# A change to a kernel

A Trainium2 kernel in raw Bass. Each change is traced through the code before it is run; then its result is given, and at the end why.

## The inputs

The reference program's inputs, by name, type and shape:

~~~text
x: float32 [4, 256, 256]
ctx_1024: float32 [4, 4096, 256]
mask_Bx1xSxS2_if1: int32 [4, 1, 256, 4096]
L0_xattn_Wv: float32 [16, 16]
L0_xattn_Wk: float32 [16, 16]
L0_xattn_Wq: float32 [16, 16]
L0_xattn_Wo: float32 [256, 256]
L0_xattn_bo: float32 [256]
L0_attn_Wq: float32 [256, 256]
L0_attn_bq: float32 [256]
L0_attn_Wk: float32 [256, 256]
L0_attn_bk: float32 [256]
L0_attn_Wv: float32 [256, 256]
L0_attn_bv: float32 [256]
L0_attn_Wo: float32 [256, 256]
L0_attn_bo: float32 [256]
L0_ffn_Wg: float32 [256, 8]
L0_ffn_We: float32 [256, 256]
L0_ffn_be: float32 [256]
L1_xattn_w_q: float32 [256, 256]
L1_xattn_w_k: float32 [256, 256]
L1_xattn_w_v: float32 [256, 256]
L1_attn_norm_w: float32 [256]
L1_attn_norm_b: float32 [256]
L1_attn_fwd_in_proj_w: float32 [512, 128]
L1_attn_fwd_conv_w: float32 [256, 1, 4]
L1_attn_fwd_conv_b: float32 [256]
L1_attn_fwd_x_proj_w: float32 [40, 256]
L1_attn_fwd_dt_proj_w: float32 [256, 8]
L1_attn_fwd_dt_proj_b: float32 [256]
L1_attn_fwd_A_log: float32 [256, 16]
L1_attn_fwd_D: float32 [256]
L1_attn_fwd_out_proj_w: float32 [128, 256]
L1_attn_bwd_in_proj_w: float32 [512, 128]
L1_attn_bwd_conv_w: float32 [256, 1, 4]
L1_attn_bwd_conv_b: float32 [256]
L1_attn_bwd_x_proj_w: float32 [40, 256]
L1_attn_bwd_dt_proj_w: float32 [256, 8]
L1_attn_bwd_dt_proj_b: float32 [256]
L1_attn_bwd_A_log: float32 [256, 16]
L1_attn_bwd_D: float32 [256]
L1_attn_bwd_out_proj_w: float32 [128, 256]
L1_ffn_tile_sigs: float32 [8, 256]
L1_ffn_W: float32 [8, 256, 256]
L1_ffn_b: float32 [8, 256]
~~~

## The kernel

This version passes the check below. Parts that the changes do not touch are left out, as marked.

~~~python
from contextlib import ExitStack
import concourse.bass as bass
from concourse import mybir
ALU = mybir.AluOpType
ACT = mybir.ActivationFunctionType
AX = mybir.AxisListType
F32 = mybir.dt.float32
BF16 = mybir.dt.bfloat16
I32 = mybir.dt.int32
U32 = mybir.dt.uint32
P = 128
B, S, E, SK = 4, 256, 256, 4096
H, D = 16, 16
T = S // P
ROWS = B * T
C = E // P
KT = SK // P
HG = 4
# ... lines 19 to 27 left out
LOW = -3.0e38
EPS = 1e-5
TOPK = 64
EX = 8
CAP = 4 * 256 // EX
VP = D + 1
class Chain:
    def __init__(self, eng, sem):
        self.eng, self.sem, self.n = eng, sem, 0
    def hold(self):
        self.n += 1
        self.eng.sem_inc(self.sem, 1)
    def restart(self):
        self.hold()
        self.eng.sem_clear(self.sem)
        self.n = 0
    def __call__(self, ins):
        self.n += 1
        ins.then_inc(self.sem, 1)
        self.eng.wait_ge(self.sem, self.n)
def row_tile(X, t):
    return X[:, bass.ds(t, 1), :].rearrange("p a d -> p (a d)")
# ... lines 50 to 56 left out
    sb = lambda name, shape, dt=F32: ctx.enter_context(nc.sbuf_tensor(f"{stage}_{name}", shape, dt))
    def sem(name):
        sems.append(nc.alloc_semaphore(f"{stage}_{name}"))
        return sems[-1]
    return ctx, sb, sem
def prepare(nc, a, X, ps, ident, identb, W2, qmax, qscratch):
    ctx, sb, sem = scope(nc, "prepare")
    with ctx:
# ... lines 65 to 69 left out
        bo = sb("bo", [P, E])
        stats = sb("stats", [P, 6])
        mv = sb("mv", [P, 2])
        ve = sb("ve", [P, 1])
        rstd = sb("rstd", [P, 1])
        mhalf = sb("mhalf", [P, 1])
        xn = sb("xn", [P, E])
        xnT = sb("xnT", [P, C, P])
        qrest = sb("qrest", [P, C, P])
        qparts = sb("qparts", [P, 3, C, ROWS, P], BF16)
        x_loaded, w_loaded, zeroed = sem("x_loaded"), sem("w_loaded"), sem("zeroed")
        m_made, m_copied, m_placed = sem("m_made"), sem("m_copied"), sem("m_placed")
        v_placed, w2_made, ident_ready = sem("v_placed"), sem("w2_made"), sem("ident_ready")
        var_ready, rstd_ready, xn_ready = sem("var_ready"), sem("rstd_ready"), sem("xn_ready")
        xn_turned, xnT_ready, q_ready, q_split = sem("xn_turned"), sem("xnT_ready"), sem("q_ready"), sem("q_split")
        q_stored, dve_step, pool_step = sem("q_stored"), sem("dve_step"), sem("pool_step")
# ... lines 86 to 144 left out
        def _(dve):
# ... lines 146 to 151 left out
            with dve.Fori(0, ROWS) as t:
                step.restart()
                x_t = row_tile(X, t)
# ... lines 155 to 172 left out
def cross_attention(nc, a, X, ps, ident, identb, W2, qmax, qscratch):
    ctx, sb, sem = scope(nc, "cross")
    with ctx:
# ... lines 176 to 189 left out
        recip = sb("recip", [P, T, HG])
# ... lines 191 to 200 left out
        bounds_ready, general_ready, pool_step = sem("bounds_ready"), sem("general_ready"), sem("pool_step")
# ... lines 202 to 204 left out
        scores_ready, exp_done, pv_done = sem("scores_ready"), sem("exp_done"), sem("pv_done")
        acc_copied, acc_turned, heads_ready = sem("acc_copied"), sem("acc_turned"), sem("heads_ready")
        heads_turned, headsT_ready, proj_ready, x_added = (
            sem("heads_turned"), sem("headsT_ready"), sem("proj_ready"), sem("x_added"))
        passed = [sem(f"passed_{e}") for e in ("act", "pe", "sp", "pool")]
        dve_step, ones_ready = sem("dve_step"), sem("ones_ready")
# ... lines 211 to 216 left out
        TURN, HEADS, PROJECT = 6, 10, 14
        block = ctx.enter_context(nc.Block())
        @block.sync
        def _(sp):
            sp.dma_start(stage[:], a["ctxT"][0]).then_inc(ctx_loaded, 16)
            with sp.Fori(0, B) as b:
                with sp.Fori(0, C) as c:
# ... lines 224 to 228 left out
                    for g in range(GC):
# ... lines 230 to 234 left out
                        for n in range(NB):
                            src = qscratch[n, bass.ds(b, 1), bass.ds(c, 1), g * HG * D:(g + 1) * HG * D, :]
# ... lines 237 to 272 left out
        def _(act):
            def exps(n, k, m):
                act.wait_ge(scores_ready, n * KT + k + 1)
                act.wait_ge(pv_done, n * KT + (FIRST[m % RING] if m < RING else m + 1))
                act.activation(probs[m % RING][:], slot(m).rearrange("p a (h q) -> p (a h) q", h=2), ACT.Exp,
                               scale=1.0 / 16.0).then_inc(exp_done, 1)
# ... lines 279 to 315 left out
        def _(pe):
            def turn(n, i):
# ... lines 318 to 328 left out
            def project(i, c):
                pe.wait_ge(headsT_ready, i + 1)
                pe.sem_inc(passed[1], 1)
                for t in range(T):
                    mm = pe.matmul(ps[:, 7, t * E:(t + 1) * E], headsT[:, t * P:(t + 1) * P],
                                   W2[:, bass.ds(c, 1), :].rearrange("p a n -> p (a n)"), start=True, stop=True)
                mm.then_inc(proj_ready, 1)
            def scores(g, k, m, rows, last):
                for j in range(HG):
                    mm = pe.matmul(slot(m)[:, j // 2, (j % 2) * S:(j % 2 + 1) * S], kstack[g][0:rows, j, k * P:(k + 1) * P],
                                   qstack[g][0:rows, j, :], start=(j % 2 == 0), stop=last, skip_group_check=True)
                return mm
# ... lines 341 to 357 left out
            def general_half(b2, i, c):
# ... lines 359 to 362 left out
                for g in range(GC):
# ... lines 364 to 382 left out
                    pe.wait_ge(heads_ready, n + 1)
                    pe.wait_ge(x_added, i + 1)
# ... lines 385 to 410 left out
            def plain_half(i, c):
# ... lines 412 to 414 left out
                for m in range(GC * KT + 2):
                    g, k = m // KT, m % KT
                    if m < GC * KT:
# ... lines 418 to 420 left out
                        scores(g, k, m, KR, True).then_inc(scores_ready, 1)
# ... lines 422 to 436 left out
            pe.sem_inc(pv_done, RING)
# ... lines 438 to 440 left out
            with pe.Fori(0, B // 2) as bb:
                with pe.Fori(0, 2) as b2:
                    with pe.Fori(0, C) as c:
                        i = (bb * 2 + b2) * C + c
                        pe.wait_ge(general_ready, i + 1)
                        pe.sem_inc(passed[1], 1)
# ... lines 447 to 456 left out
        def _(dve):
# ... lines 458 to 481 left out
            def divide(n, g):
                dve.wait_ge(acc_turned, n + 2)
                turned = ps[:, 7, 0:S].rearrange("p (t j v) -> p t j v", t=T, j=HG)
                step(dve.reciprocal(recip[:], turned[:, :, :, D]))
                dve.tensor_tensor(heads[:, :, g * HG * D:(g + 1) * HG * D].rearrange("p t (j d) -> p t j d", d=D), turned[:, :, :, 0:D],
                                  recip[:].unsqueeze(3).to_broadcast([P, T, HG, D]), ALU.mult).then_inc(heads_ready, 1)
            def add(i, tile):
                dve.wait_ge(proj_ready, i + 1)
                step.hold()
                for t in range(T):
                    x_t = row_tile(X, tile + t)
                    ins = dve.tensor_tensor(x_t, x_t, ps[:, 7, t * E:(t + 1) * E], ALU.add)
                    if t < T - 1:
                        step(ins)
                ins.then_inc(x_added, 1)
            def reduce_natural(n):
# ... lines 498 to 502 left out
                step(dve.tensor_scalar(rest[:, 0, :], shift[:], -1.0, None, ALU.mult))
                step(dve.tensor_copy(shiftp[:, :, 0], rest[:, 0, :]))
                step(dve.tensor_tensor(rest[:, 1, :], rest[:, 0, :], shiftp[:, :, 0], ALU.subtract))
                step(dve.tensor_copy(shiftp[:, :, 1], rest[:, 1, :]))
                dve.tensor_tensor(shiftp[:, :, 2], rest[:, 1, :], shiftp[:, :, 1], ALU.subtract).then_inc(shift_ready, 1)
            def maxima_of(n, way):
                step.hold()
                with dve.If(way == 1):
# ... lines 511 to 513 left out
                with dve.Else():
                    dve.sem_inc(natural_reduced, NAT)
                    dve.sem_inc(shift_ready, 1)
                    dve.sem_inc(dve_step, used)
            for i in range(GC):
                dve.memset(values[i][:], 1.0).then_inc(dve_step, 1)
                dve.memset(kstack[i][96:128, :, :], 1.0).then_inc(ones_ready, 1)
            dve.memset(bounds[:, 2:3], 0.0).then_inc(dve_step, 1)
# ... lines 522 to 525 left out
            dve.sem_inc(heads_ready, 1)
            dve.sem_inc(x_added, 1)
            dve.wait_ge(dve_step, 3)
# ... lines 529 to 532 left out
                    place_mask(t, piece, t * PIECES + piece)
            split(0)
            with dve.Fori(0, B // 2) as bb:
                with dve.Fori(0, 2) as b2:
                    with dve.Fori(0, C) as c:
                        b = bb * 2 + b2
                        i = b * C + c
                        n = i * GC
                        step.restart()
                        dve.wait_ge(general_ready, i + 1)
                        step.hold()
                        way = dve.value_load(general[0:1, 0:1])
                        dve.sem_inc(way_read, 1)
                        with dve.If(i > 0):
                            divide(n - 1, GC - 1)
                            add(i - 1, (b + c + B - 1) % B * T)
                            step.restart()
                        with dve.Else():
                            step.restart()
                        place_values(n + 1, 1)
                        maxima_of(n, way)
                        step.restart()
                        with dve.If(b < B - 1):
                            for piece in range(PIECES):
                                place_mask((1 - b2) * T + c, piece, (T + i) * PIECES + piece)
                            step.restart()
                        with dve.Else():
                            step.restart()
                        dve.wait_ge(stack_loaded[1], (i + 1) * (16 * PER))
                        step.hold()
                        with dve.If(i < B * C - 1):
                            split(i + 1)
                            step.restart()
                        with dve.Else():
                            step.restart()
                        divide(n, 0)
                        dve.wait_ge(heads_ready, n + 2)
                        step.restart()
                        with dve.If(i < B * C - 1):
                            place_values(n + 2, 0)
                            step.restart()
                        with dve.Else():
                            step.restart()
                        maxima_of(n + 1, way)
            divide(B * H // HG - 1, GC - 1)
            add(B * C - 1, ROWS - T)
            dve.wait_ge(x_added, B * C + 1)
def self_attention(nc, a, X, ps, ident):
    ctx, sb, sem = scope(nc, "self")
    with ctx:
        wqT = sb("wqT", [P, C, HG, HG, 32])
        wkT = sb("wkT", [P, C, HG, HG, 32])
        wvT = sb("wvT", [P, C, E])
        woT = sb("woT", [P, C, E])
        bq = sb("bq", [P, HG])
        bk = sb("bk", [P, HG])
        bv = sb("bv", [P, E])
        bo = sb("bo", [P, E])
        stats = sb("stats", [P, T, 6])
        mv = sb("mv", [P, T, 2])
        ve = sb("ve", [P, T])
        rstd = sb("rstd", [P, T])
# ... lines 595 to 605 stand in the diff
        nmax = sb("nmax", [P, 2])
# ... lines 607 to 612 stand in the diff
        w_loaded, w_zeroed, mhalf_ready = sem("w_loaded"), sem("w_zeroed"), sem("mhalf_ready")
# ... lines 614 to 631 stand in the diff
            sp.wait_ge(w_zeroed, 4)
            for w, name in ((wqT, "wq1T"), (wkT, "wk1T")):
                for c in range(C):
                    sp.dma_start(w[:, c, :, :, 0:D].rearrange("p g j d -> p (g j) d"),
                                 a[name][c * P:(c + 1) * P, :].rearrange("p (h d) -> p h d", d=D)).then_inc(w_loaded, 16)
            for w, name in ((wvT, "wv1T"), (woT, "wo1T")):
                sp.dma_start(w[:], a[name].rearrange("(c p) n -> p c n", p=P)).then_inc(w_loaded, 16)
            for w, name in ((bv, "bv1"), (bo, "bo1")):
                sp.dma_start(w[:], a[name].partition_broadcast(P)).then_inc(w_loaded, 16)
            for w, name in ((bq, "bq1"), (bk, "bk1")):
                for j in range(HG):
# ... lines 643 to 833 stand in the diff
        self.ve, self.rstd, self.mhalf = sb("ve", [P, T]), sb("rstd", [P, T]), sb("mhalf", [P, T])
        self.xn, self.xnT, self.bank = sb("xn", [P, T, E]), sb("xnT", [P, C, S]), bank
        self.var_ready, self.rstd_ready, self.xn_ready = sem("var_ready"), sem("rstd_ready"), sem("xn_ready")
        self.xn_turned, self.xnT_ready = sem("xn_turned"), sem("xnT_ready")
    def vector(self, dve, step, tile, b):
        for t in range(T):
            step(dve.bn_stats(self.stats[:, t], tile(t)))
            step(dve.bn_aggr(self.mv[:, t], self.stats[:, t]))
        dve.tensor_scalar(self.ve[:], self.mv[:, :, 1], EPS, None, ALU.add).then_inc(self.var_ready, 1)
        dve.wait_ge(self.rstd_ready, b + 1)
        for t in range(T):
            step(dve.tensor_scalar(self.xn[:, t], tile(t), self.mv[:, t, 0:1], self.rstd[:, t:t + 1], ALU.subtract, ALU.mult))
        dve.sem_inc(self.xn_ready, 1)
    def gpsimd(self, pool, b):
        pool.wait_ge(self.var_ready, b + 1)
        pool.tensor_tensor(self.rstd[:], self.ve[:], self.mhalf[:], ALU.pow).then_inc(self.rstd_ready, 1)
    def tensor(self, pe, b, ident):
        pe.wait_ge(self.xn_ready, b + 1)
        for c in range(C):
            for t in range(T):
                mm = pe.transpose(self.bank[:, c * S + t * P:c * S + (t + 1) * P], self.xn[:, t, c * P:(c + 1) * P], ident[:])
        mm.then_inc(self.xn_turned, 1)
    def scalar(self, act, b):
        act.wait_ge(self.xn_turned, b + 1)
        act.copy(self.xnT[:], self.bank.rearrange("p (c s) -> p c s", c=C)).then_inc(self.xnT_ready, 1)
def argmax_row(dve, step, lg, best, idx, idxf, oh, count):
    for t in range(T):
        step(dve.max(best[:, t], lg[:, t]))
        step(dve.max_index(idx[:, t], best[:, t], lg[:, t]))
    step(dve.tensor_copy(idxf[:], idx[:, :, 0]))
    for t in range(T):
        step(dve.tensor_scalar(oh[:, t], count[:], idxf[:, t:t + 1], None, ALU.is_equal))
def experts(nc, a, X, ps, ident):
    ctx, sb, sem = scope(nc, "moe")
    with ctx:
        norm = Norm(sb, sem, ps[:, 0, :])
        wg = sb("wg", [P, C, EX])
        we = sb("we", [P, C, E])
        be = sb("be", [P, E])
        count = sb("count", [P, EX])
        upto = sb("upto", [P, P])
        ones = sb("ones", [P, P])
        lg = sb("lg", [P, T, EX])
        best = sb("best", [P, T, 8])
        idx = sb("idx", [P, T, 8], U32)
        idxf = sb("idxf", [P, T])
        oh = sb("oh", [P, T, EX])
        seen = sb("seen", [P, EX])
        nmax = sb("nmax", [P, T])
        ex = sb("ex", [P, T, EX])
        den = sb("den", [P, T])
        gate = sb("gate", [P, T])
        place = sb("place", [P, T, EX])
        rank = sb("rank", [P, T])
        keep = sb("keep", [P, T])
        hb = sb("hb", [P, T, E])
        loaded, consts, consts2 = sem("loaded"), sem("consts"), sem("consts2")
        lg_made, h_made, nmax_ready, den_ready = sem("lg_made"), sem("h_made"), sem("nmax_ready"), sem("den_ready")
        oh_ready, place_made, x_added, dve_step = sem("oh_ready"), sem("place_made"), sem("x_added"), sem("dve_step")
        lgp = ps[:, 1, 0:T * EX].rearrange("p (t e) -> p t e", t=T)
        hp = ps[:, 2, :].rearrange("p (t n) -> p t n", t=T)
        pp = ps[:, 3, 0:T * EX].rearrange("p (t e) -> p t e", t=T)
# ... lines 896 to 902 left out
        def _(pool):
            pool.memset(norm.mhalf[:], -0.5).then_inc(consts, 1)
# ... lines 905 to 914 left out
        def _(act):
            with act.Fori(0, B) as b:
                norm.scalar(act, b)
                act.wait_ge(nmax_ready, b + 1)
                for t in range(T):
                    act.activation(ex[:, t], lg[:, t], ACT.Exp, bias=nmax[:, t:t + 1], accum_out=den[:, t:t + 1]).then_inc(den_ready, 1)
        @block.tensor
        def _(pe):
            pe.wait_ge(loaded, 48)
            pe.wait_ge(consts2, 1)
            with pe.Fori(0, B) as b:
                norm.tensor(pe, b, ident)
                pe.wait_ge(norm.xnT_ready, b + 1)
                for t in range(T):
                    for c in range(C):
                        mm = pe.matmul(lgp[:, t], norm.xnT[:, c, t * P:(t + 1) * P], wg[:, c, :], start=(c == 0), stop=(c == C - 1))
                mm.then_inc(lg_made, 1)
                for t in range(T):
                    for c in range(C):
                        mm = pe.matmul(hp[:, t], norm.xnT[:, c, t * P:(t + 1) * P], we[:, c, :], start=(c == 0), stop=(c == C - 1))
# ... lines 935 to 943 left out
        def _(dve):
            step = Chain(dve, dve_step)
            dve.wait_ge(loaded, 48)
            dve.wait_ge(consts, 5)
            with dve.Fori(0, B) as b:
# ... lines 949 to 955 left out
                dve.tensor_scalar(nmax[:], best[:, :, 0], -1.0, None, ALU.mult).then_inc(nmax_ready, 1)
# ... lines 957 to 967 left out
                for t in range(T):
                    ins = dve.scalar_tensor_tensor(out=tile(t), in0=hb[:, t], scalar=keep[:, t:t + 1], in1=tile(t), op0=ALU.mult, op1=ALU.add)
                    ins.then_inc(x_added, 1)
                dve.wait_ge(x_added, T * b + T)
def context_attention(nc, a, X, ps, ident):
    ctx, sb, sem = scope(nc, "ctx")
    with ctx:
# ... lines 975 to 979 left out
        wvT = sb("wvT", [P, C, E])
        G = sb("G", [P, C, E])
        qT = sb("qT", [P, C, S])
# ... lines 983 to 986 left out
        nmax = sb("nmax", [P, T])
        den = sb("den", [P, T, M])
        recip = sb("recip", [P, T])
        pT = sb("pT", [P, 2, 4 * P])
# ... lines 991 to 995 left out
        q_made, qT_ready, scores_made, scores_copied = sem("q_made"), sem("qT_ready"), sem("scores_made"), sem("scores_copied")
        mx_ready, nmax_ready, exp_ready = sem("mx_ready"), sem("nmax_ready"), sem("exp_ready")
        turned, pT_ready, pv_done, o_ready = sem("turned"), sem("pT_ready"), sem("pv_done"), sem("o_ready")
        o_turned, oT_ready, proj_ready, dve_step = sem("o_turned"), sem("oT_ready"), sem("proj_ready"), sem("dve_step")
        x_added = sem("x_added")
        MC, WC = T * M, T * W
        slot = lambda m: ps[:, 2 * (m % 2):2 * (m % 2) + 2, :]
        turn = lambda w: ps[:, 4 + w % 2, :]
        acc, wide = ps[:, 6, 0:E], ps[:, 7, :]
        block = ctx.enter_context(nc.Block())
        @block.sync
        def _(sp):
            for w, name in ((wq, "wq2"), (wk, "wk2"), (wvT, "wv2T")):
                sp.dma_start(w[:], a[name].rearrange("(c p) n -> p c n", p=P)).then_inc(loaded, 16)
            with sp.Fori(0, B) as b:
                for m in range(M):
                    sp.wait_ge(scores_made, MC * b + M + m + 1)
                    for c in range(C):
                        sp.dma_start(kx[:, m, c, :], a["ctxT"][bass.ds(b * C + c, 1), :, m * MW:(m + 1) * MW].rearrange("a p k -> p (a k)")).then_inc(k_loaded[m], 16)
                for m in range(M):
                    sp.wait_ge(pv_done, WC * b + W + 2 * m + 2)
# ... lines 1017 to 1019 left out
        def _(pool):
            pool.memset(norm.mhalf[:], -0.5).then_inc(consts, 1)
# ... lines 1022 to 1025 left out
        def _(act):
            act.sem_inc(scores_copied, 2)
            act.wait_ge(g_made, 1)
            act.copy(G[:].rearrange("p c n -> p (c n)"), wide).then_inc(g_copied, 1)
            with act.Fori(0, B) as b:
                norm.scalar(act, b)
                act.wait_ge(q_made, b + 1)
                act.copy(qT[:].rearrange("p c s -> p (c s)"), wide).then_inc(qT_ready, 1)
                for t in range(T):
                    for m in range(M):
                        n = (b * T + t) * M + m
                        act.wait_ge(scores_made, MC + n + 1)
                        act.copy(sc[:, t, m * MW:(m + 1) * MW], slot(m).rearrange("p a k -> p (a k)")).then_inc(scores_copied, 1)
                for t in range(T):
                    act.wait_ge(nmax_ready, b * T + t + 1)
                    for m in range(M):
                        part = sc[:, t, m * MW:(m + 1) * MW]
                        act.activation(part, part, ACT.Exp, scale=1.0 / 16.0, bias=nmax[:, t:t + 1], accum_out=den[:, t, m:m + 1]).then_inc(exp_ready, 1)
                act.wait_ge(o_turned, b + 1)
                act.copy(oT[:].rearrange("p c s -> p (c s)"), wide).then_inc(oT_ready, 1)
        @block.tensor
        def _(pe):
            pe.sem_inc(scores_made, MC)
            pe.sem_inc(pv_done, WC)
# ... lines 1050 to 1055 left out
            with pe.Fori(0, B) as b:
                norm.tensor(pe, b, ident)
                pe.wait_ge(norm.xnT_ready, b + 1)
# ... lines 1059 to 1073 left out
                for t in range(T):
                    n = (b * T + t) * W
                    def product(w):
                        if t == 0 and w % 2 == 0:
                            pe.wait_ge(v_loaded[w // 2], 16 * (b + 1))
                        if w == 0:
                            pe.wait_ge(o_ready, b * T + t + 1)
                        pe.wait_ge(pT_ready, n + w + 3)
                        for i in range(4):
                            mm = pe.matmul(acc, pT[:, w % 2, i * P:(i + 1) * P], vx[:, 4 * w + i, :], start=(w == 0 and i == 0), stop=(w == W - 1 and i == 3))
                        mm.then_inc(pv_done, 1)
# ... lines 1085 to 1141 left out
def state_space(nc, a, X, ps, ident):
    ctx, sb, sem = scope(nc, "ssm")
    with ctx:
# ... lines 1145 to 1154 left out
        A = sb("A", [P, 2, C, N_STATE])
# ... lines 1156 to 1178 left out
        dt_made, v_ready, l_ready, dt_ready, diag_ready = sem("dt_made"), sem("v_ready"), sem("l_ready"), sem("dt_ready"), sem("diag_ready")
        act_step, dve_step = sem("act_step"), sem("dve_step")
        b_made, c_made, bu_done, hc_ready, summed = sem("b_made"), sem("c_made"), sem("bu_done"), sem("hc_ready"), sem("summed")
        decay_ready, scanned, gated, out_made, x_added = sem("decay_ready"), sem("scanned"), sem("gated"), sem("out_made"), sem("x_added")
# ... lines 1183 to 1211 left out
        def _(act):
# ... lines 1213 to 1221 left out
            for d in range(2):
# ... lines 1223 to 1247 left out
                def decays(n, last):
                    for j in range(2):
                        act.wait_ge(scanned, d * N_STATE + n + j + 1)
                        for k in range(C):
                            ins = act.activation(decay[j][:, k], dt[:, k], ACT.Exp, scale=A[:, d, k, bass.ds(n + j, 1)])
# ... lines 1253 to 1324 left out
        def _(dve):
# ... lines 1326 to 1336 left out
            with dve.Fori(0, B) as b:
                step.restart()
                tile = lambda t: row_tile(X, b * T + t)
                for k in range(2):
                    src = tile if k == 0 else (lambda t: norm.xn[:, t])
# ... lines 1342 to 1412 left out
def routed(nc, a, X, ps, ident, out):
    ctx, sb, sem = scope(nc, "ffn")
    with ctx:
# ... lines 1416 to 1419 left out
        bias = sb("bias", [EX, E])
        count = sb("count", [P, EX])
        lg = sb("lg", [P, T, EX])
        best = sb("best", [P, T, 8])
# ... lines 1424 to 1430 left out
        y_made, y_used, x_added, stored, dve_step = sem("y_made"), sem("y_used"), sem("x_added"), sem("stored"), sem("dve_step")
# ... lines 1432 to 1519 left out
def program(nc, a, out, qscratch, last=9):
    with ExitStack() as ctx:
        X = ctx.enter_context(nc.sbuf_tensor("X", [P, ROWS, E], F32))
        ident = ctx.enter_context(nc.sbuf_tensor("ident", [P, P], F32))
# ... lines 1524 to 1526 left out
        ps = ctx.enter_context(nc.psum_tensor("ps", [P, 8, 512], F32))
# ... lines 1528 to 1540 left out
        stored = ctx.enter_context(nc.semaphore("stored"))
# ... lines 1542 to 1579 left out
def kernel(**inputs):
# ... lines 1581 to 1586 left out
    qscratch = nc.dram_tensor("qscratch", (NB, B, C, P, S), BF16, kind="Internal").ap()
# ... lines 1588 to 1590 left out
~~~

## The check

Each version is built for the chip and then run in the instruction-level simulator with its race detector on. The run must end, and the outputs must be finite and agree with the reference within bounds. A version can fail by a data race, a semaphore race, a deadlock, NaN or inf, wrong values, a read of memory that it has not written, or a refusal by the build. The simulator fills memory that was never written with NaN and refuses most reads of bytes that still belong to an earlier tile. The race detector takes semaphore waits and drains, with what follows from them, as order. Queue order serves between TensorE's matmuls and transposes, except in the row-tile case below; on another engine it does not order a compute instruction's write after an earlier compute instruction's read, whatever the distance. It also counts as data races, when nothing orders them, two engines on one PSUM bank and 32-partition quadrant, reads included; two matmuls from different row tiles of one tiling mode into one bank and quadrant; and two Pool instructions in which different Q7 cores both read or both write the same 16 partitions, the cores being counted from each operand's start partition. A wait on an engine's compute instruction covers its earlier compute instructions. Most reads of SBUF or PSUM bytes last written under another tensor's name are refused, padding included.

## Change 1, to the kernel above

~~~diff
--- before.py
+++ after.py
@@ -595,11 +595,12 @@
         mhalf = sb("mhalf", [P, T])
         xn = sb("xn", [P, T, E])
         xnT = sb("xnT", [P, C, S])
-        qT = sb("qT", [P, HG, S])
-        kT = sb("kT", [P, HG, S])
-        v = sb("v", [P, T, H, VP])
-        qg = sb("qg", [P, S])
-        kg = sb("kg", [P, HG, S])
+        NG = H // HG
+        qT = sb("qT", [P, 2 * NG, S])
+        kT = sb("kT", [P, 2 * NG, S])
+        v = sb("v", [P, 2 * T, H, VP])
+        qg = sb("qg", [P, 2, S])
+        kg = sb("kg", [P, 2, HG, S])
         s = sb("s", [P, 2, 2, S])
         top = sb("top", [P, 2, TOPK // 8, 8])
         work = sb("work", [P, 2, S])
@@ -607,6 +608,7 @@
         e = sb("e", [P, 2, S])
         pm = sb("pm", [P, 2, S])
         pT = sb("pT", [P, 2, T, P])
+        sums = sb("sums", [P, T, HG, VP])
         recip = sb("recip", [P, T, HG])
         ao = sb("ao", [P, T, E])
         aoT = sb("aoT", [P, C, S])
@@ -614,18 +616,21 @@
         var_ready, rstd_ready, xn_ready = sem("var_ready"), sem("rstd_ready"), sem("xn_ready")
         xn_turned, xnT_ready = sem("xn_turned"), sem("xnT_ready")
         qk_made, qk_copied, v_made, v_ready = sem("qk_made"), sem("qk_copied"), sem("v_made"), sem("v_ready")
-        kg_ready, scores_made, first_max, scores_read = sem("kg_ready"), sem("scores_made"), sem("first_max"), sem("scores_read")
-        scores_copied = sem("scores_copied")
+        kg_ready, scores_made, scores_copied = sem("kg_ready"), sem("scores_made"), sem("scores_copied")
+        first_max, scores_read = sem("first_max"), sem("scores_read")
         nmax_ready, e_ready, pm_ready, pm_turned = sem("nmax_ready"), sem("e_ready"), sem("pm_ready"), sem("pm_turned")
-        pT_ready, pv_done, heads_ready = sem("pT_ready"), sem("pv_done"), sem("heads_ready")
+        pT_ready, pv_done, sums_copied, heads_ready = sem("pT_ready"), sem("pv_done"), sem("sums_copied"), sem("heads_ready")
         ao_turned, aoT_ready, proj_ready, x_added = sem("ao_turned"), sem("aoT_ready"), sem("proj_ready"), sem("x_added")
         dve_step, pool_step = sem("dve_step"), sem("pool_step")
-        passed, passed2 = sem("passed"), sem("passed2")
-        NG = H // HG
-        UNITS = HG * T
-        pair, turn, wide = ps[:, 0, :], ps[:, 1, :], ps[:, 2, :]
-        sums = wide[:, 0:T * HG * VP].rearrange("p (t j v) -> p t j v", t=T, j=HG)
-        unit = lambda u: (2 * (u // 4) + u % 2, u // 2 % 2)
+        passed = [sem(f"passed_{e}") for e in ("act", "pe", "pool")]
+        GP = HG * T // 2
+        NP = NG * GP
+        pair = lambda q: ps[:, q % 2, :]
+        turn, made, qk, vals, turned_x, wide = (ps[:, i, :] for i in range(2, 8))
+        made = made[:, 0:T * HG * VP].rearrange("p (t j v) -> p t j v", t=T, j=HG)
+        where = lambda q: (q // GP, 2 * (q % GP // T), q % T)
+        NORM, TURN_X, QK, V = 2, 3, 4, 8
+        TURN_AO, PROJECT, ADD = 2, 3, 4
         block = ctx.enter_context(nc.Block())
         @block.sync
         def _(sp):
@@ -643,191 +648,298 @@
                     sp.dma_start(w[32 * j:32 * j + D, :], a[name][j]).then_inc(w_loaded, 16)
         @block.gpsimd
         def _(pool):
-            pool.memset(mhalf[:], -0.5).then_inc(mhalf_ready, 1)
+            step = Chain(pool, pool_step)
+            def root(b):
+                pool.wait_ge(var_ready, b + 1)
+                pool.tensor_tensor(rstd[:], ve[:], mhalf[:], ALU.pow).then_inc(rstd_ready, 1)
             for w in (wqT, wkT, bq, bk):
                 pool.memset(w[:], 0.0).then_inc(w_zeroed, 1)
+            pool.memset(mhalf[:], -0.5).then_inc(mhalf_ready, 1)
             pool.memset(kg[:], 0.0).then_inc(mhalf_ready, 1)
-            step = Chain(pool, pool_step)
             pool.wait_ge(mhalf_ready, 2)
+            root(0)
             with pool.Fori(0, B) as b:
-                pool.wait_ge(var_ready, b + 1)
-                pool.tensor_tensor(rstd[:], ve[:], mhalf[:], ALU.pow).then_inc(rstd_ready, 1)
-                pool.wait_ge(qk_copied, 2 * NG * (b + 1))
-                pool.sem_inc(passed2, 1)
-                with pool.Fori(0, NG) as g:
+                for g in range(NG):
+                    if g == NG - 1:
+                        with pool.If(b < B - 1):
+                            root(b + 1)
                     n = b * NG + g
-                    pool.wait_ge(scores_made, n * HG + 1)
+                    pool.wait_ge(qk_copied, 2 * n + 3)
+                    pool.wait_ge(scores_made, n * GP + 1)
                     step.restart()
-                    step(pool.tensor_copy(qg[:], row_tile(qT, g)))
+                    step(pool.tensor_copy(qg[:, g % 2], row_tile(qT, b % 2 * NG + g)))
                     for j in range(HG):
                         rows = slice(32 * j, 32 * j + 32)
-                        step(pool.tensor_copy(kg[rows, j, :], kT[rows, bass.ds(g, 1), :].rearrange("p a q -> p (a q)")))
+                        step(pool.tensor_copy(kg[rows, g % 2, j, :], kT[rows, bass.ds(b % 2 * NG + g, 1), :].rearrange("p a q -> p (a q)")))
                     pool.sem_inc(kg_ready, 1)
         @block.scalar
         def _(act):
-            act.sem_inc(e_ready, 3)
-            act.sem_inc(pT_ready, 2)
-            act.sem_inc(scores_copied, 1)
+            def take_x(b):
+                act.wait_ge(xn_turned, b + 1)
+                act.copy(xnT[:], turned_x.rearrange("p (c s) -> p c s", c=C)).then_inc(xnT_ready, 1)
+            def take_qk(b, par, g):
+                act.wait_ge(qk_made, b * NG + g + 1)
+                act.sem_inc(passed[0], 1)
+                act.activation(row_tile(qT, par * NG + g), qk[:, 0:S], ACT.Identity, bias=bq[:, g:g + 1]).then_inc(qk_copied, 1)
+                act.activation(row_tile(kT, par * NG + g), qk[:, S:2 * S], ACT.Identity, bias=bk[:, g:g + 1]).then_inc(qk_copied, 1)
+            def take_scores(r, q):
+                act.wait_ge(scores_made, r + GP + 2)
+                act.wait_ge(scores_read, r + 1)
+                act.copy(s[:, q % 2].rearrange("p j k -> p (j k)"), pair(q)).then_inc(scores_copied, 1)
+            act.sem_inc(pT_ready, 1)
+            act.sem_inc(qk_copied, 1)
+            act.sem_inc(scores_copied, 2)
+            act.sem_inc(sums_copied, 1)
             act.wait_ge(w_loaded, 256)
+            take_x(0)
+            for g in range(NG):
+                take_qk(0, 0, g)
+            for q in range(2):
+                take_scores(q, q)
             with act.Fori(0, B) as b:
-                act.wait_ge(xn_turned, b + 1)
-                act.copy(xnT[:], turn.rearrange("p (c s) -> p c s", c=C)).then_inc(xnT_ready, 1)
-                for g in range(NG):
-                    act.wait_ge(qk_made, b * NG + g + 1)
-                    act.activation(qT[:, g, :], pair[:, 0:S], ACT.Identity, bias=bq[:, g:g + 1]).then_inc(qk_copied, 1)
-                    act.activation(kT[:, g, :], pair[:, S:2 * S], ACT.Identity, bias=bk[:, g:g + 1]).then_inc(qk_copied, 1)
-                with act.Fori(0, NG) as g:
-                    n = (b * NG + g) * UNITS
-                    def turned(u):
-                        act.wait_ge(pm_turned, n + u + 3)
-                        act.wait_ge(pv_done, n + u + 1)
-                        act.copy(pT[:, u % 2].rearrange("p t q -> p (t q)"), turn[:, 0:S]).then_inc(pT_ready, 1)
-                    def copied(p):
-                        act.wait_ge(scores_made, (b * NG + g) * HG + p + 2)
-                        act.wait_ge(scores_read, n + 2 * p + 1)
-                        act.copy(s[:, p % 2].rearrange("p j k -> p (j k)"), pair).then_inc(scores_copied, 1)
-                    copied(0)
-                    copied(1)
-                    for u in range(UNITS):
-                        act.wait_ge(first_max, n + u + 1)
-                        act.mul(nmax[:, u % 2:u % 2 + 1], top[:, u % 2, 0, 0:1], -0.25).then_inc(nmax_ready, 1)
-                        act.wait_ge(nmax_ready, n + u + 1)
-                        act.wait_ge(pm_ready, n + u + 1)
-                        act.activation(e[:, u % 2], s[:, u // 2 % 2, u % 2], ACT.Exp, scale=0.25,
-                                       bias=nmax[:, u % 2:u % 2 + 1]).then_inc(e_ready, 1)
-                        if u >= 1:
-                            turned(u - 1)
-                        if u % 2 == 1 and u // 2 + 2 < HG:
-                            copied(u // 2 + 2)
-                    turned(UNITS - 1)
-                act.wait_ge(ao_turned, b + 1)
-                act.copy(aoT[:], turn.rearrange("p (c s) -> p c s", c=C)).then_inc(aoT_ready, 1)
+                for q in range(NP):
+                    r = b * NP + q
+                    act.wait_ge(first_max, r + 1)
+                    act.mul(nmax[:], top[:, :, 0, 0], -0.25).then_inc(nmax_ready, 1)
+                    act.wait_ge(nmax_ready, r + 1)
+                    act.wait_ge(pm_ready, 2 * r + 2)
+                    for j in range(2):
+                        act.activation(e[:, j], s[:, q % 2, j], ACT.Exp, scale=0.25, bias=nmax[:, j:j + 1]).then_inc(e_ready, 1)
+                    act.wait_ge(e_ready, 2 * r + 2)
+                    if q + 2 < NP:
+                        take_scores(r + 2, q)
+                    else:
+                        act.sem_inc(passed[0], 1)
+                        with act.If(b < B - 1):
+                            take_scores(r + 2, q)
+                    if q == TURN_X:
+                        with act.If(b < B - 1):
+                            take_x(b + 1)
+                    if QK <= q < QK + NG:
+                        with act.If(b < B - 1):
+                            take_qk(b + 1, (b + 1) % 2, q - QK)
+                    if q == TURN_AO:
+                        with act.If(b > 0):
+                            act.wait_ge(ao_turned, b + 1)
+                            act.copy(aoT[:], wide.rearrange("p (c s) -> p c s", c=C)).then_inc(aoT_ready, 1)
+                    act.wait_ge(pm_turned, r + 2)
+                    act.wait_ge(pv_done, r + 1)
+                    act.copy(pT[:].rearrange("p j t q -> p (j t q)"), turn).then_inc(pT_ready, 1)
+                    if q % GP == GP - 1:
+                        act.wait_ge(pv_done, r + 2)
+                        act.wait_ge(heads_ready, b * NG + q // GP + 1)
+                        act.copy(sums[:], made).then_inc(sums_copied, 1)
+            act.wait_ge(ao_turned, B + 1)
+            act.copy(aoT[:], wide.rearrange("p (c s) -> p c s", c=C)).then_inc(aoT_ready, 1)
         @block.tensor
         def _(pe):
-            pe.sem_inc(pm_turned, 2)
-            pe.sem_inc(pv_done, 2)
-            pe.sem_inc(scores_made, 1)
-            pe.wait_ge(w_loaded, 256)
-            with pe.Fori(0, B) as b:
+            def turn_x(b):
                 pe.wait_ge(xn_ready, b + 1)
                 for c in range(C):
                     for t in range(T):
-                        mm = pe.transpose(turn[:, c * S + t * P:c * S + (t + 1) * P], xn[:, t, c * P:(c + 1) * P], ident[:])
+                        mm = pe.transpose(turned_x[:, c * S + t * P:c * S + (t + 1) * P], xn[:, t, c * P:(c + 1) * P], ident[:])
                 mm.then_inc(xn_turned, 1)
+            def make_qk(b, g):
                 pe.wait_ge(xnT_ready, b + 1)
-                for g in range(NG):
-                    if g >= 1:
-                        pe.wait_ge(qk_copied, 2 * NG * b + 2 * g)
-                    for i, w in enumerate((wqT, wkT)):
-                        for c in range(C):
-                            mm = pe.matmul(pair[:, i * S:(i + 1) * S], w[:, c, g].rearrange("p j d -> p (j d)"), xnT[:, c, :],
-                                           start=(c == 0), stop=(c == C - 1))
-                    mm.then_inc(qk_made, 1)
-                for t in range(T):
+                pe.wait_ge(qk_copied, 2 * (b * NG + g) + 1)
+                for i, w in enumerate((wqT, wkT)):
                     for c in range(C):
-                        mm = pe.matmul(wide[:, t * E:(t + 1) * E], xnT[:, c, t * P:(t + 1) * P], wvT[:, c, :],
+                        mm = pe.matmul(qk[:, i * S:(i + 1) * S], w[:, c, g].rearrange("p j d -> p (j d)"), xnT[:, c, :],
+                                       start=(c == 0), stop=(c == C - 1))
+                mm.then_inc(qk_made, 1)
+            def make_v(b):
+                pe.wait_ge(v_ready, b + 1)
+                for t in range(T):
+                    for c in range(C):
+                        mm = pe.matmul(vals[:, t * E:(t + 1) * E], xnT[:, c, t * P:(t + 1) * P], wvT[:, c, :],
                                        start=(c == 0), stop=(c == C - 1))
                 mm.then_inc(v_made, 1)
-                pe.wait_ge(qk_copied, 2 * NG * (b + 1))
-                pe.wait_ge(v_ready, b + 1)
-                pe.sem_inc(passed, 1)
-                with pe.Fori(0, NG) as g:
-                    q = b * NG + g
-                    n = q * UNITS
-                    pe.wait_ge(kg_ready, q + 1)
-                    pe.wait_ge(heads_ready, q + 1)
-                    def scores(p):
-                        pe.wait_ge(scores_copied, q * HG + p + 1)
-                        j, t = unit(2 * p)
-                        pe.matmul(pair, qg[:, t * P:(t + 1) * P], kg[:, j:j + 2, :].rearrange("p j k -> p (j k)"),
-                                  start=True, stop=True).then_inc(scores_made, 1)
-                    def product(u):
-                        j, t = unit(u)
-                        pe.wait_ge(pT_ready, n + u + 3)
-                        for k in range(T):
-                            mm = pe.matmul(sums[:, t, j, :], pT[:, u % 2, k, :],
-                                           v[:, k, bass.ds(g * HG + j, 1), :].rearrange("p a v -> p (a v)"), start=(k == 0), stop=(k == T - 1))
-                        mm.then_inc(pv_done, 1)
-                    scores(0)
-                    scores(1)
-                    for u in range(UNITS):
-                        pe.wait_ge(pm_ready, n + u + 3)
-                        pe.wait_ge(pT_ready, n + u + 2)
-                        for k in range(T):
-                            mm = pe.transpose(turn[:, k * P:(k + 1) * P], pm[:, u % 2, k * P:(k + 1) * P], ident[:])
-                        mm.then_inc(pm_turned, 1)
-                        if u % 2 == 1 and u // 2 + 2 < HG:
-                            scores(u // 2 + 2)
-                        if u >= 1:
-                            product(u - 1)
-                    product(UNITS - 1)
+            def turn_ao(b):
                 pe.wait_ge(heads_ready, (b + 1) * NG + 1)
+                pe.wait_ge(x_added, b + 1)
                 for c in range(C):
                     for t in range(T):
-                        mm = pe.transpose(turn[:, c * S + t * P:c * S + (t + 1) * P], ao[:, t, c * P:(c + 1) * P], ident[:])
+                        mm = pe.transpose(wide[:, c * S + t * P:c * S + (t + 1) * P], ao[:, t, c * P:(c + 1) * P], ident[:])
                 mm.then_inc(ao_turned, 1)
+            def project(b):
                 pe.wait_ge(aoT_ready, b + 1)
                 for t in range(T):
                     for c in range(C):
                         mm = pe.matmul(wide[:, t * E:(t + 1) * E], aoT[:, c, t * P:(t + 1) * P], woT[:, c, :],
                                        start=(c == 0), stop=(c == C - 1))
                 mm.then_inc(proj_ready, 1)
+            def scores(r, G, q):
+                g, j, t = where(q)
+                pe.wait_ge(kg_ready, G + 1)
+                pe.wait_ge(scores_copied, r + 1)
+                pe.matmul(pair(q), qg[:, g % 2, t * P:(t + 1) * P], kg[:, g % 2, j:j + 2, :].rearrange("p j k -> p (j k)"),
+                          start=True, stop=True).then_inc(scores_made, 1)
+            pe.sem_inc(pm_turned, 1)
+            pe.sem_inc(pv_done, 1)
+            pe.sem_inc(ao_turned, 1)
+            pe.sem_inc(scores_made, GP + 1)
+            pe.wait_ge(w_loaded, 256)
+            turn_x(0)
+            for g in range(NG):
+                make_qk(0, g)
+            make_v(0)
+            for q in range(2):
+                scores(q, 0, q)
+            with pe.Fori(0, B) as b:
+                for q in range(NP):
+                    g, j0, t = where(q)
+                    r = b * NP + q
+                    if q + 2 < NP:
+                        scores(r + 2, b * NG + (q + 2) // GP, q + 2)
+                    else:
+                        with pe.If(b < B - 1):
+                            scores(r + 2, b * NG + NG, q + 2 - NP)
+                    if q == TURN_X:
+                        with pe.If(b < B - 1):
+                            turn_x(b + 1)
+                    if QK <= q < QK + NG:
+                        with pe.If(b < B - 1):
+                            make_qk(b + 1, q - QK)
+                    if q == TURN_AO:
+                        with pe.If(b > 0):
+                            turn_ao(b - 1)
+                    if q == PROJECT:
+                        with pe.If(b > 0):
+                            project(b - 1)
+                    if q == V:
+                        with pe.If(b < B - 1):
+                            make_v(b + 1)
+                    pe.wait_ge(pm_ready, 2 * r + 4)
+                    pe.wait_ge(pT_ready, r + 1)
+                    for i in range(2):
+                        for k in range(T):
+                            mm = pe.transpose(turn[:, (i * T + k) * P:(i * T + k + 1) * P], pm[:, i, k * P:(k + 1) * P], ident[:])
+                    mm.then_inc(pm_turned, 1)
+                    pe.wait_ge(pT_ready, r + 2)
+                    if q == 0:
+                        pe.wait_ge(v_ready, b + 2)
+                    if q % GP == 0:
+                        pe.wait_ge(sums_copied, b * NG + g + 1)
+                    pe.sem_inc(passed[1], 1)
+                    for i in range(2):
+                        for k in range(T):
+                            mm = pe.matmul(made[:, t, j0 + i, :], pT[:, i, k, :],
+                                           v[:, bass.ds(b % 2 * T + k, 1), g * HG + j0 + i, :].rearrange("p a v -> p (a v)"),
+                                           start=(k == 0), stop=(k == T - 1))
+                    mm.then_inc(pv_done, 1)
+            turn_ao(B - 1)
+            project(B - 1)
         @block.vector
         def _(dve):
             step = Chain(dve, dve_step)
-            dve.memset(v[:], 1.0).then_inc(dve_step, 1)
-            dve.wait_ge(dve_step, 1)
-            dve.sem_inc(scores_read, 3)
-            dve.sem_inc(pm_ready, 2)
-            dve.sem_inc(heads_ready, 1)
-            dve.wait_ge(w_loaded, 256)
-            with dve.Fori(0, B) as b:
+            def normalise(b, bt):
                 step.restart()
                 for t in range(T):
-                    step(dve.bn_stats(stats[:, t], row_tile(X, b * T + t)))
+                    step(dve.bn_stats(stats[:, t], row_tile(X, bt + t)))
                     step(dve.bn_aggr(mv[:, t], stats[:, t]))
                 dve.tensor_scalar(ve[:], mv[:, :, 1], EPS, None, ALU.add).then_inc(var_ready, 1)
                 dve.wait_ge(rstd_ready, b + 1)
-                for t in range(T):
-                    step(dve.tensor_scalar(xn[:, t], row_tile(X, b * T + t), mv[:, t, 0:1], rstd[:, t:t + 1], ALU.subtract, ALU.mult))
+                step.hold()
+                for t in range(T):
+                    step(dve.tensor_scalar(xn[:, t], row_tile(X, bt + t), mv[:, t, 0:1], rstd[:, t:t + 1], ALU.subtract, ALU.mult))
                 dve.sem_inc(xn_ready, 1)
                 for t in range(T):
-                    step(dve.tensor_tensor(row_tile(X, b * T + t), row_tile(X, b * T + t), bo[:], ALU.add))
+                    step(dve.tensor_tensor(row_tile(X, bt + t), row_tile(X, bt + t), bo[:], ALU.add))
+                step.restart()
+            def add_v(b, par):
+                step.restart()
                 dve.wait_ge(v_made, b + 1)
-                for t in range(T):
-                    step(dve.tensor_tensor(v[:, t, :, 0:D], wide[:, t * E:(t + 1) * E].rearrange("p (h d) -> p h d", d=D),
+                step.hold()
+                for t in range(T):
+                    step(dve.tensor_tensor(v[:, bass.ds(par * T + t, 1), :, 0:D].rearrange("p a h d -> p (a h) d"),
+                                           vals[:, t * E:(t + 1) * E].rearrange("p (h d) -> p h d", d=D),
                                            bv[:].rearrange("p (h d) -> p h d", d=D), ALU.add))
                 dve.sem_inc(v_ready, 1)
-                with dve.Fori(0, NG) as g:
-                    q = b * NG + g
-                    n = q * UNITS
-                    step.restart()
-                    for u in range(UNITS):
-                        w = work[:, u % 2]
-                        dve.wait_ge(scores_copied, q * HG + u // 2 + 2)
-                        for r in range(TOPK // 8):
-                            if r == 0:
-                                step.hold()
-                            best, src = top[:, u % 2, r], (s[:, u // 2 % 2, u % 2] if r == 0 else w)
-                            step(dve.max(best, src))
-                            if r == 0:
-                                dve.sem_inc(first_max, 1)
-                            step(dve.match_replace(w, best, src, LOW))
-                            if r == 0:
-                                dve.sem_inc(scores_read, 1)
-                        dve.wait_ge(e_ready, n + u + 4)
-                        dve.wait_ge(pm_turned, n + u + 1)
-                        dve.scalar_tensor_tensor(out=pm[:, u % 2], in0=w, scalar=LOW, in1=e[:, u % 2], op0=ALU.is_equal, op1=ALU.mult).then_inc(pm_ready, 1)
-                    dve.wait_ge(pv_done, n + UNITS + 2)
-                    step(dve.reciprocal(recip[:], sums[:, :, :, D]))
-                    dve.tensor_tensor(ao[:, :, bass.ds(g * (HG * D), HG * D)].rearrange("p t (j d) -> p t j d", d=D), sums[:, :, :, 0:D],
-                                      recip[:].unsqueeze(3).to_broadcast([P, T, HG, D]), ALU.mult).then_inc(heads_ready, 1)
+                step.restart()
+            def divide(n, g):
+                dve.wait_ge(sums_copied, n + 2)
+                step(dve.reciprocal(recip[:], sums[:, :, :, D]))
+                dve.tensor_tensor(ao[:, :, g * HG * D:(g + 1) * HG * D].rearrange("p t (j d) -> p t j d", d=D), sums[:, :, :, 0:D],
+                                  recip[:].unsqueeze(3).to_broadcast([P, T, HG, D]), ALU.mult).then_inc(heads_ready, 1)
+            def add(b, bt):
                 dve.wait_ge(proj_ready, b + 1)
                 step.restart()
                 for t in range(T):
-                    x_t = row_tile(X, b * T + t)
-                    step(dve.tensor_tensor(x_t, x_t, wide[:, t * E:(t + 1) * E], ALU.add))
+                    step(dve.tensor_tensor(row_tile(X, bt + t), row_tile(X, bt + t), wide[:, t * E:(t + 1) * E], ALU.add))
                 dve.sem_inc(x_added, 1)
+                step.restart()
+            def select(r, q):
+                dve.wait_ge(scores_copied, r + 3)
+                dve.wait_ge(pm_ready, 2 * r + 2)
+                step.restart()
+                done = [0, 0]
+                def next(i, ins):
+                    step.n += 1
+                    ins.then_inc(dve_step, 1)
+                    done[i] = step.n
+                for turn in range(TOPK // 8):
+                    for i in range(2):
+                        if done[i]:
+                            dve.wait_ge(dve_step, done[i])
+                        if turn == 1 and i == 1:
+                            dve.sem_inc(scores_read, 1)
+                        next(i, dve.max(top[:, i, turn], s[:, q % 2, i] if turn == 0 else work[:, i]))
+                    for i in range(2):
+                        dve.wait_ge(dve_step, done[i])
+                        if turn == 0 and i == 1:
+                            dve.sem_inc(first_max, 1)
+                        next(i, dve.match_replace(work[:, i], top[:, i, turn], s[:, q % 2, i] if turn == 0 else work[:, i], LOW))
+                dve.wait_ge(dve_step, step.n)
+                dve.wait_ge(e_ready, 2 * r + 2)
+                dve.wait_ge(pm_turned, r + 1)
+                step.hold()
+                for i in range(2):
+                    dve.scalar_tensor_tensor(out=pm[:, i], in0=work[:, i], scalar=LOW, in1=e[:, i], op0=ALU.is_equal, op1=ALU.mult).then_inc(pm_ready, 1)
+            dve.memset(v[:], 1.0).then_inc(dve_step, 1)
+            step.n = 1
+            dve.wait_ge(dve_step, 1)
+            dve.sem_inc(scores_read, 2)
+            dve.sem_inc(pm_ready, 2)
+            dve.sem_inc(heads_ready, 1)
+            dve.sem_inc(v_ready, 1)
+            dve.sem_inc(x_added, 1)
+            dve.wait_ge(w_loaded, 256)
+            normalise(0, 0)
+            add_v(0, 0)
+            with dve.Fori(0, B) as b:
+                for q in range(NP):
+                    select(b * NP + q, q)
+                    step.hold()
+                    if q == 0:
+                        with dve.If(b > 0):
+                            step.restart()
+                            divide(b * NG - 1, NG - 1)
+                            step.restart()
+                        with dve.Else():
+                            step.restart()
+                    elif q % GP == 0:
+                        if q == GP:
+                            dve.wait_ge(ao_turned, b + 1)
+                            step.hold()
+                        divide(b * NG + q // GP - 1, q // GP - 1)
+                    if q == NORM:
+                        with dve.If(b < B - 1):
+                            normalise(b + 1, (b + 1) % B * T)
+                        with dve.Else():
+                            step.restart()
+                    if q == ADD:
+                        with dve.If(b > 0):
+                            add(b - 1, (b + B - 1) % B * T)
+                        with dve.Else():
+                            step.restart()
+                    if q == V + 1:
+                        with dve.If(b < B - 1):
+                            add_v(b + 1, (b + 1) % 2)
+                        with dve.Else():
+                            step.restart()
+            step.restart()
+            divide(B * NG - 1, NG - 1)
+            add(B - 1, ROWS - T)
 class Norm:
     def __init__(self, sb, sem, bank):
         self.stats, self.mv = sb("stats", [P, T, 6]), sb("mv", [P, T, 2])
~~~

### Trace

1. Hunks in order.
   - Buffers: qT and kT grow to 8 slots, v to 4, qg and kg to 2; a new SBUF `sums` appears. Growth is about 16 KiB per partition, small beside roughly 208 KiB.
   - Semaphores: `sums_copied` is new and `passed` becomes a list. Banks: pair 0/1, turn 2, made 3, qk 4, vals 5, turned_x 6, wide 7. NG=4, GP=4, NP=16.
   - Pool: memset order, `root`, and alternating qg/kg halves.
   - Scalar, tensor, vector: a 16-pair pipeline across batches, with work for b+1 and b-1 placed at fixed q under `If`.

2. Pool. `scores_made` starts at GP+1=5 and the wait is 4n+1. For n=0 and 1 (1, 5) the seed suffices, since both halves are fresh. For n=2, 9 means scores 0..3 are done, so half 0 is free; n=4 needs 17, scores 0..11, through group 2. `qk_copied` starts at 1 and 2n+3 means n+1 groups copied. mhalf and kg memsets are waited on by `mhalf_ready` 2. Could `root`, which pool itself does not wait for, meet kg copies on other Q7 cores? The qg copy that follows starts at partition 0 like `root`, and its `step` wait covers the earlier instruction before any shifted copy.

3. Scores and s. PE waits `scores_copied` r+1, seed 2: r=2 needs the copy of r=0, same bank. Scalar waits `scores_made` r+6 = 5+(r+1), and `scores_read` r+1, seed 2: r=2 needs select 0. `scores_read` is raised at turn 1, i=1, after the wait for i=1's first match_replace, which covers i=0's. Scalar rewrites s[q%2] only after `e_ready` 2r+2. Vector waits `scores_copied` r+3. All counts agree up to r=63; the `If(b < B-1)` on both engines skips r=64 and 65 alike.

4. Select. Does a sequencer `sem_inc` on `dve_step` get ahead of a pending engine increment? `dve.wait_ge(dve_step, step.n)` precedes `step.hold()`, and the pm writes increment `pm_ready`. At the next select `pm_ready` 2r+2 (seed 2) covers them before `restart` and before work is rewritten. `top` turn 0 is rewritten only after `e_ready` 2r+2 of the previous pair, which follows Scalar's `mul`. nmax is rewritten after `e_ready`; e after `pm_ready` 2r+2, meaning pair r-1 consumed. Closed.

5. turn, pT, made. PE waits `pm_ready` 2r+4 (pair r written) and `pT_ready` r+1 (seed 1, bank 2 read). Scalar waits `pm_turned` r+2 and `pv_done` r+1 before writing pT. Vector waits `pm_turned` r+1 before pm. Four 128-column transposes fill exactly 512 columns. Bank 3 holds 136 columns; each (t, j) group finishes before the next start, and a start clears bits, not data, as the Trainium skill's PSUM page states, so finished sums survive.

6. sums. At q=3 Scalar waits `pv_done` r+2 and `heads_ready` 4b+1 (seed 1, all earlier divides) and copies bank 3. PE's first product of group g waits `sums_copied` 4b+g+1 (seed 1), so bank 3 is free. Divide n waits `sums_copied` n+2. At q=4, n=4b: 4b+2, the copy at Scalar q=3. At q=0, n=4b-1: 4b+1, the copy at q=15 of the previous batch. After the loop: 17 = 1+16. recip's reuse lies across a whole select with `dve_step` waits, so its write after read is ordered.

7. ao and wide. PE q=2, b>0: `heads_ready` 4b+1 is met by Vector's divide at q=0; `x_added` b, seed 1, means earlier adds finished. Scalar waits `ao_turned` b+1, seed 1. Project at q=3 waits `aoT_ready` b, add at q=4 `proj_ready` b. Vector waits `ao_turned` b+1 before rewriting ao at q=4. The tail: `ao_turned` reaches 5 = B+1, `x_added` 4 is met by seed plus three adds.

8. Next batch. Normalise(b+1) at q=2 rewrites xn; `v_made` b+1, already awaited, covers turn_x(b). It needs `rstd_ready` b+2 from pool's g=3. Can pool get there? It must finish g=2, needing `scores_made` 16b+9, score 16b+3, issued at PE q=1, and `qk_copied` from earlier. Yes. PE needs group 3's kg only at q=10, whose pool wait 16b+13 is met by score 16b+7 at PE q=5. No cycle.

9. turn_x at q=3 rewrites bank 6 after PE saw `xnT_ready` b+1 in make_qk. Scalar rewrites xnT after `xn_turned` b+2, a later PE instruction than make_v(b); the Trainium skill's TensorE page says MATMULs complete in program order. make_qk at q=4..7 waits `qk_copied` 2n+1. Scalar issues take_scores before take_x/take_qk, matching PE's order. qT slot reuse from b-1 is ordered through `kg_ready`, scores and `scores_made`.

10. v. make_v(b+1) at q=8 waits `v_ready` b+2 (seed 1). add_v at q=9 waits `v_made` b+2, which follows every product of b-1 that read that half. Products at q=0 wait `v_ready` b+2, batch b's add. The ones column comes from the memset over all four slots, waited on before the loop.

11. Chain counts across branches. Both arms at q=0, 2, 4, 9 end in `restart`, so n=0 either way. At q=4, 8 and 12 divide continues from `hold`, which matches the hardware count; every select restarts, so the back edge carries no stale n. Waits on other engines before register-addressed work or `If` are followed by `hold`, `restart` or `sem_inc(passed...)`.

12. Operands. nmax's input `top[:, :, 0, 0]` is [P,2]; add_v and add have one PSUM input each; divide's inputs are SBUF at partition 0; Pool touches only SBUF. w_loaded is still 16 DMAs, 256. Register use of the 16-fold unrolling cannot be formed from the printed lines.

13. Forecast: no fault found. The riskiest new access is the early write of v's other half by add_v; `dve.wait_ge(v_made, b + 1)`, fed by a matmul behind the old products, closes it. The likeliest residue is a missed ordering race. A pass is expected.

Verdict before the run: it passes the check (chance of passing: 82 in 100).

### Result

The version passed the check.

## Why change 1 passed

A near version failed with a data race:

~~~text
RaceCondition: Single-core race (core 0)
WRITE(self_ao) without proper synchronization with prior op READ(self_ao) which is PE instruction #4435, but this WRITE is only synchronized with PE instructions through #4429.
Prior Instruction I-6138 :  PE Matmult wait:S[self_heads_ready]>=R[PE_tmp_5951] out=[dt.float32@ps_set+3072:[[4096, 128], [1, 128]]] in=[dt.float32@ident_set:[[128, 128], [1, 128]], dt.float32@self_ao_set:[[512, 128], [1, 128]]] start_tensor_calc=True stop_tensor_calc=True is_transpose=True tile_size=(128, 128) tile_position=(0, 0) 
[cut]
~~~

From that version to this one (the hunks that bear on the fault; 3 others are left out):

~~~diff
--- before.py
+++ after.py
@@ -631,5 +631,5 @@
         where = lambda q: (q // GP, 2 * (q % GP // T), q % T)
         NORM, TURN_X, QK, V = 2, 3, 4, 8
-        TURN_AO, PROJECT, ADD = 4, 5, 6
+        TURN_AO, PROJECT, ADD = 2, 3, 4
         block = ctx.enter_context(nc.Block())
         @block.sync
@@ -777,4 +777,5 @@
             pe.sem_inc(pm_turned, 1)
             pe.sem_inc(pv_done, 1)
+            pe.sem_inc(ao_turned, 1)
             pe.sem_inc(scores_made, GP + 1)
             pe.wait_ge(w_loaded, 256)
@@ -918,4 +919,7 @@
                             step.restart()
                     elif q % GP == 0:
+                        if q == GP:
+                            dve.wait_ge(ao_turned, b + 1)
+                            step.hold()
                         divide(b * NG + q // GP - 1, q // GP - 1)
                     if q == NORM:
~~~

The place most easily broken is the reuse of `ao`: `divide` for group 0 of batch b overwrites columns that `turn_ao(b - 1)` must still read. Its data wait, `dve.wait_ge(sums_copied, n + 2)`, reaches PE only through Scalar's copy at q=3, which follows the pair-3 products; it covers the transposes only if they come before those products. Two changes protect it now.

Vector runs `dve.wait_ge(ao_turned, b + 1)` at `q == GP`; with the seed `pe.sem_inc(ao_turned, 1)`, b=1 needs 2, which is the seed plus `turn_ao(0)`. Also, `TURN_AO` is 2, so the transposes precede the pair-2 and pair-3 turns on PE. `select` at q=4 waits `pm_turned` r+1, meaning pairs through q=3 are turned. By the check's rule a wait on an engine's compute instruction covers its earlier compute instructions.

In the near version `TURN_AO` was 4 and the `ao_turned` wait was absent. The waits before the `divide` at q=4 still covered PE only through the pair-3 products, while the transposes came after them. The message says the same: WRITE(self_ao) against a PE transpose reading `self_ao`, synchronized only through #4429 while the read is #4435. The writer is cut; only `divide` writes `ao`, and the later groups' calls follow waits on turns issued after those transposes, which leaves the group-0 `divide` at q=4. Either protection alone was not run. The deciding rule, a write after another engine's read needs a wait covering that read, comes from the check and the message.

The trace in hindsight. Step 7 decided it: "Vector waits `ao_turned` b+1 before rewriting ao at q=4", with the seed of 1 counted. It did not note that the `pm_turned` wait in `select` also covers the transposes at q=2. Step 13 named v's other half as the riskiest access, a different place from the one where the near version broke, but step 7 had already closed that one. Step 12 left register use open because it cannot be formed from the printed lines; the pass settles that the build accepts it. The pass also settles step 13's doubt about a missed ordering race for the simulator, though not for a chip.

To carry over. When the tail of one batch is moved into the next batch's loop, check for each single-copy buffer that the next batch's first overwrite waits on the last delayed read or, where that read is a compute instruction's, on a compute instruction or an explicit drain issued after it on the reading engine, counting the semaphore's seed.
